# DLRM tower: prologue loads, Gram write-out and the top MLP rescheduled over the SP, ACT, PE and DVE queues

A Trainium2 kernel in raw Bass, reviewed for correctness before it was run.

## The reference

~~~python
import numpy as np
import jax
import jax.numpy as jnp
def _softmax(x, axis=-1):
    return jax.nn.softmax(x, axis=axis)
def _gelu(x):
    return jax.nn.gelu(x, approximate=True)
def _silu(x):
    return jax.nn.silu(x)
def _sigmoid(x):
    return jax.nn.sigmoid(x)
def _layernorm(x, axis=-1, eps=1e-05):
    m = jnp.mean(x, axis=axis, keepdims=True)
    v = jnp.var(x, axis=axis, keepdims=True)
    return (x - m) / jnp.sqrt(v + eps)
def _scatter_add(tgt, idx, src, axis=0):
    return tgt.at[idx].add(src)
def _segment_sum(src, seg, n):
    return jax.ops.segment_sum(src, seg, n)
kernel_name = 'mk_dlrm_tower_d1_rec_r8_bf24d7'
def setup_inputs(seed: int=0):
    np.random.seed(seed)
    _w = jnp.asarray
    def _rec_inputs():
        import jax
        import jax.numpy as jnp
        _tk = jax.random.key(seed)
        ids = jnp.stack([jax.random.randint(jax.random.fold_in(_tk, 200 + f), (512,), 0, v, jnp.int32) for f, v in enumerate([1000, 12500, 1250, 1250, 1250, 1250, 1000, 12500, 1000, 1250, 1000, 1000, 12500, 125000, 12500, 1000, 12500, 1000, 12500, 12500, 1000, 1000, 12500, 1000, 1000, 1250])], axis=1)
        tbl_0 = 0.05 * jax.random.normal(jax.random.fold_in(_tk, 500 + 0), (1000, 128), jnp.float32)
        tbl_1 = 0.05 * jax.random.normal(jax.random.fold_in(_tk, 500 + 1), (12500, 128), jnp.float32)
        tbl_2 = 0.05 * jax.random.normal(jax.random.fold_in(_tk, 500 + 2), (1250, 128), jnp.float32)
        tbl_3 = 0.05 * jax.random.normal(jax.random.fold_in(_tk, 500 + 3), (1250, 128), jnp.float32)
        tbl_4 = 0.05 * jax.random.normal(jax.random.fold_in(_tk, 500 + 4), (1250, 128), jnp.float32)
        tbl_5 = 0.05 * jax.random.normal(jax.random.fold_in(_tk, 500 + 5), (1250, 128), jnp.float32)
        tbl_6 = 0.05 * jax.random.normal(jax.random.fold_in(_tk, 500 + 6), (1000, 128), jnp.float32)
        tbl_7 = 0.05 * jax.random.normal(jax.random.fold_in(_tk, 500 + 7), (12500, 128), jnp.float32)
        tbl_8 = 0.05 * jax.random.normal(jax.random.fold_in(_tk, 500 + 8), (1000, 128), jnp.float32)
        tbl_9 = 0.05 * jax.random.normal(jax.random.fold_in(_tk, 500 + 9), (1250, 128), jnp.float32)
        tbl_10 = 0.05 * jax.random.normal(jax.random.fold_in(_tk, 500 + 10), (1000, 128), jnp.float32)
        tbl_11 = 0.05 * jax.random.normal(jax.random.fold_in(_tk, 500 + 11), (1000, 128), jnp.float32)
        tbl_12 = 0.05 * jax.random.normal(jax.random.fold_in(_tk, 500 + 12), (12500, 128), jnp.float32)
        tbl_13 = 0.05 * jax.random.normal(jax.random.fold_in(_tk, 500 + 13), (125000, 128), jnp.float32)
        tbl_14 = 0.05 * jax.random.normal(jax.random.fold_in(_tk, 500 + 14), (12500, 128), jnp.float32)
        tbl_15 = 0.05 * jax.random.normal(jax.random.fold_in(_tk, 500 + 15), (1000, 128), jnp.float32)
        tbl_16 = 0.05 * jax.random.normal(jax.random.fold_in(_tk, 500 + 16), (12500, 128), jnp.float32)
        tbl_17 = 0.05 * jax.random.normal(jax.random.fold_in(_tk, 500 + 17), (1000, 128), jnp.float32)
        tbl_18 = 0.05 * jax.random.normal(jax.random.fold_in(_tk, 500 + 18), (12500, 128), jnp.float32)
        tbl_19 = 0.05 * jax.random.normal(jax.random.fold_in(_tk, 500 + 19), (12500, 128), jnp.float32)
        tbl_20 = 0.05 * jax.random.normal(jax.random.fold_in(_tk, 500 + 20), (1000, 128), jnp.float32)
        tbl_21 = 0.05 * jax.random.normal(jax.random.fold_in(_tk, 500 + 21), (1000, 128), jnp.float32)
        tbl_22 = 0.05 * jax.random.normal(jax.random.fold_in(_tk, 500 + 22), (12500, 128), jnp.float32)
        tbl_23 = 0.05 * jax.random.normal(jax.random.fold_in(_tk, 500 + 23), (1000, 128), jnp.float32)
        tbl_24 = 0.05 * jax.random.normal(jax.random.fold_in(_tk, 500 + 24), (1000, 128), jnp.float32)
        tbl_25 = 0.05 * jax.random.normal(jax.random.fold_in(_tk, 500 + 25), (1250, 128), jnp.float32)
        _rk = jax.random.fold_in(_tk, 7)
        r_dense_features = -0.000520686 + 1.00062 * jax.random.normal(jax.random.fold_in(_rk, 101), (512, 128), jnp.float32)
        W_top1 = 0.0405887 * jax.random.normal(jax.random.fold_in(_tk, 801), (607, 512), jnp.float32)
        W_top2 = 0.0441942 * jax.random.normal(jax.random.fold_in(_tk, 802), (512, 256), jnp.float32)
        W_top3 = 0.0625 * jax.random.normal(jax.random.fold_in(_tk, 803), (256, 1), jnp.float32)
        b_top1 = jnp.zeros((512,), jnp.float32)
        b_top2 = jnp.zeros((256,), jnp.float32)
        return (r_dense_features, ids, tbl_0, tbl_1, tbl_2, tbl_3, tbl_4, tbl_5, tbl_6, tbl_7, tbl_8, tbl_9, tbl_10, tbl_11, tbl_12, tbl_13, tbl_14, tbl_15, tbl_16, tbl_17, tbl_18, tbl_19, tbl_20, tbl_21, tbl_22, tbl_23, tbl_24, tbl_25, W_top1, b_top1, W_top2, b_top2, W_top3)
    r_dense_features, ids, tbl_0, tbl_1, tbl_2, tbl_3, tbl_4, tbl_5, tbl_6, tbl_7, tbl_8, tbl_9, tbl_10, tbl_11, tbl_12, tbl_13, tbl_14, tbl_15, tbl_16, tbl_17, tbl_18, tbl_19, tbl_20, tbl_21, tbl_22, tbl_23, tbl_24, tbl_25, W_top1, b_top1, W_top2, b_top2, W_top3 = _rec_inputs()
    def _L0_rec_setup():
        import jax, jax.numpy as jnp
        import numpy as np
        NUM_SPARSE = 26
        EMBED_DIM = 128
        BATCH = 2048
        key = jax.random.key(seed)
        k1, k2 = jax.random.split(key)
        dense_features = jax.random.normal(k1, (BATCH, EMBED_DIM), dtype=jnp.float32)
        sparse_features = jax.random.normal(k2, (BATCH, NUM_SPARSE, EMBED_DIM), dtype=jnp.float32)
        return {'dense_features': dense_features, 'sparse_features': sparse_features}
    _L0_rec_all = _L0_rec_setup()
    _L0_rec_in = {k: v for k, v in _L0_rec_all.items() if k in ()}
    del _L0_rec_all
    return {'r_dense_features': r_dense_features, 'ids': ids, 'tbl_0': tbl_0, 'tbl_1': tbl_1, 'tbl_2': tbl_2, 'tbl_3': tbl_3, 'tbl_4': tbl_4, 'tbl_5': tbl_5, 'tbl_6': tbl_6, 'tbl_7': tbl_7, 'tbl_8': tbl_8, 'tbl_9': tbl_9, 'tbl_10': tbl_10, 'tbl_11': tbl_11, 'tbl_12': tbl_12, 'tbl_13': tbl_13, 'tbl_14': tbl_14, 'tbl_15': tbl_15, 'tbl_16': tbl_16, 'tbl_17': tbl_17, 'tbl_18': tbl_18, 'tbl_19': tbl_19, 'tbl_20': tbl_20, 'tbl_21': tbl_21, 'tbl_22': tbl_22, 'tbl_23': tbl_23, 'tbl_24': tbl_24, 'tbl_25': tbl_25, 'W_top1': W_top1, 'b_top1': b_top1, 'W_top2': W_top2, 'b_top2': b_top2, 'W_top3': W_top3}
def reference(r_dense_features, ids, tbl_0, tbl_1, tbl_2, tbl_3, tbl_4, tbl_5, tbl_6, tbl_7, tbl_8, tbl_9, tbl_10, tbl_11, tbl_12, tbl_13, tbl_14, tbl_15, tbl_16, tbl_17, tbl_18, tbl_19, tbl_20, tbl_21, tbl_22, tbl_23, tbl_24, tbl_25, W_top1, b_top1, W_top2, b_top2, W_top3):
    import jax
    import jax.numpy as jnp
    def _L0_rec_ref(dense_features, sparse_features):
        import jax, jax.numpy as jnp
        import numpy as np
        NUM_SPARSE = 26
        EMBED_DIM = 128
        BATCH = 2048
        F = NUM_SPARSE + 1
        combined = jnp.concatenate([dense_features[:, None, :], sparse_features], axis=1)
        interactions = jnp.einsum('bfd,bgd->bfg', combined, combined)
        iu, ju = jnp.triu_indices(F, k=1)
        interactions_flat = interactions[:, iu, ju]
        return jnp.concatenate([dense_features, interactions_flat], axis=1)
    e = jnp.stack([tbl_0[ids[:, 0]], tbl_1[ids[:, 1]], tbl_2[ids[:, 2]], tbl_3[ids[:, 3]], tbl_4[ids[:, 4]], tbl_5[ids[:, 5]], tbl_6[ids[:, 6]], tbl_7[ids[:, 7]], tbl_8[ids[:, 8]], tbl_9[ids[:, 9]], tbl_10[ids[:, 10]], tbl_11[ids[:, 11]], tbl_12[ids[:, 12]], tbl_13[ids[:, 13]], tbl_14[ids[:, 14]], tbl_15[ids[:, 15]], tbl_16[ids[:, 16]], tbl_17[ids[:, 17]], tbl_18[ids[:, 18]], tbl_19[ids[:, 19]], tbl_20[ids[:, 20]], tbl_21[ids[:, 21]], tbl_22[ids[:, 22]], tbl_23[ids[:, 23]], tbl_24[ids[:, 24]], tbl_25[ids[:, 25]]], axis=1)
    z = _L0_rec_ref(r_dense_features, e)
    z = z.reshape(z.shape[0], -1)
    h = jnp.concatenate([z, r_dense_features], axis=1)
    h = jnp.maximum(h @ W_top1 + b_top1, 0.0)
    h = jnp.maximum(h @ W_top2 + b_top2, 0.0)
    y = h @ W_top3
    return y
_drawn_inputs = setup_inputs
def setup_inputs(seed=0):
    import zlib
    import numpy as np
    out = dict(_drawn_inputs(seed))
    spreads = {'b_top1': (0.0, 0.1), 'b_top2': (0.0, 0.1)}
    factors = {}
    for name, (base, spread) in spreads.items():
        noise = np.random.default_rng([zlib.crc32(name.encode()), seed]).standard_normal(out[name].shape)
        drawn = base * np.exp(spread * noise) if base else spread * noise
        out[name] = jnp.asarray(drawn.astype(out[name].dtype))
    for name, factor in factors.items():
        out[name] = (out[name] * factor).astype(out[name].dtype)
    return out
~~~

## The kernel before

This version passed the check below.

~~~python
from contextlib import ExitStack
import concourse.bass as bass
from concourse import mybir
F32 = mybir.dt.float32
F32R = mybir.dt.float32r
I32 = mybir.dt.int32
ALU = mybir.AluOpType
ACT = mybir.ActivationFunctionType
P = 128
QUAD = 32
SLOTS_PER_BANK = 4
GROUP = P // QUAD
GROUPS_PER_BANK = 4
BLOCK_BANKS = 2
BLOCK = GROUPS_PER_BANK * BLOCK_BANKS
PICK_CHUNKS = 8
MAX_PICKED = 8
def dlrm_tower(nc, dense, ids, pick_ids, pick_tables, tables, w_pairs, w_dense, b1, w2, b2, w3, out):
    B, D = dense.shape
    NG = len(tables)
    NP, V, _ = pick_tables.shape
    PV = V // PICK_CHUNKS
    SLOTS = 1 + NG
    NF = SLOTS + NP
    ND = (NF - 1) // 2
    NW = NF + ND
    KP, KC, H1 = w_pairs.shape
    FC = NF // KC
    H2 = w2.shape[1]
    N1, N2 = H1 // P, H2 // P
    TILES = B // P
    QUARTETS = [list(range(s, min(s + SLOTS_PER_BANK, SLOTS))) for s in range(0, SLOTS, SLOTS_PER_BANK)]
    NQ = len(QUARTETS)
    BLOCKS = P // (GROUP * BLOCK)
    assert D == P and B == 512 and NF % 2 == 1 and NF <= QUAD and KP == FC * ND
    assert V % PICK_CHUNKS == 0 and PV <= P and NP % 2 == 0 and TILES % 2 == 0
    gram_dram = [nc.dram_tensor(f"gram_dram{i}", (NF, NW, P), F32, kind="Internal").ap() for i in range(2)]
    with ExitStack() as ctx:
        def sb(name, shape, dt=F32):
            return ctx.enter_context(nc.sbuf_tensor(name, shape, dt))
        def psum(name, shape):
            return ctx.enter_context(nc.psum_tensor(name, shape, F32))
        def sem(name):
            return ctx.enter_context(nc.semaphore(name))
        table = [sb(f"table{i}", [PV, PICK_CHUNKS, D]) for i in range(2)]
        table_hi = [sb(f"table_hi{i}", [PV, PICK_CHUNKS, D], F32R) for i in range(2)]
        table_lo = [sb(f"table_lo{i}", [PV, PICK_CHUNKS, D], F32R) for i in range(2)]
        wanted = [sb(f"wanted{i}", [PV, B], I32) for i in range(2)]
        row_number = sb("row_number", [PV, PICK_CHUNKS])
        distance = sb("distance", [PV, B])
        row_negated = sb("row_negated", [PV, 1])
        onehot = [sb(f"onehot{i}", [PV, PICK_CHUNKS, B], F32R) for i in range(2)]
        picked_t = sb("picked_t", [P, NP, B])
        ids_sb = sb("ids_sb", [P, TILES, NG], I32)
        rows = [sb(f"rows{i}", [P, SLOTS, D]) for i in range(2)]
        identity = sb("identity", [P, P])
        feat_t = [sb(f"feat_t{i}", [P, P, QUAD]) for i in range(2)]
        dense_t = sb("dense_t", [P, TILES, P])
        gram = [sb(f"gram{i}", [NF, NF, P]) for i in range(2)]
        pairs = [sb(f"pairs{i}", [KP, KC, P]) for i in range(2)]
        w_pairs_sb = sb("w_pairs_sb", [KP, KC, H1])
        w_dense_sb = sb("w_dense_sb", [P, 2, H1])
        w_dense_sum = sb("w_dense_sum", [P, H1])
        w2_sb = sb("w2_sb", [P, N1, H2])
        w3_sb = sb("w3_sb", [P, N2])
        b1_sb = sb("b1_sb", [P, N1])
        b2_sb = sb("b2_sb", [P, N2])
        h1 = sb("h1", [P, N1, P])
        h2 = sb("h2", [P, N2, P])
        y_all = sb("y_all", [1, B])
        transposed_ps = [psum(f"transposed_ps{i}", [P, SLOTS_PER_BANK, P]) for i in range(2)]
        gram_ps = [psum(f"gram_ps{i}", [P, BLOCK_BANKS, 512]) for i in range(2)]
        h1_ps = psum("h1_ps", [P, B])
        h2_ps = psum("h2_ps", [P, B])
        picked_ps = [h1_ps, h2_ps]
        table_loaded = [sem(f"table_loaded{i}") for i in range(2)]
        wanted_loaded = [sem(f"wanted_loaded{i}") for i in range(2)]
        row_number_made = sem("row_number_made")
        hi_made = sem("hi_made")
        lo_made = sem("lo_made")
        onehot_made = sem("onehot_made")
        row_negated_made = sem("row_negated_made")
        distance_made = sem("distance_made")
        last_onehot_made = sem("last_onehot_made")
        picked = sem("picked")
        picked_copied = sem("picked_copied")
        picked_placed = sem("picked_placed")
        ids_loaded = sem("ids_loaded")
        dense_loaded = [sem(f"dense_loaded{i}") for i in range(2)]
        weights_loaded = sem("weights_loaded")
        identity_zeroed = sem("identity_zeroed")
        identity_made = sem("identity_made")
        gathered = [[sem(f"gathered{i}_{f}") for f in range(NG)] for i in range(2)]
        transposed = sem("transposed")
        evacuated = sem("evacuated")
        pads_zeroed = sem("pads_zeroed")
        weights_summed = sem("weights_summed")
        dense_t_made = sem("dense_t_made")
        gram_done = sem("gram_done")
        gram_copied = sem("gram_copied")
        gram_written = sem("gram_written")
        pairs_read = [sem(f"pairs_read{i}") for i in range(2)]
        layer1_done = sem("layer1_done")
        layer2_done = sem("layer2_done")
        layer3_done = sem("layer3_done")
        h1_made = sem("h1_made")
        h2_made = sem("h2_made")
        y_made = sem("y_made")
        out_written = sem("out_written")
        def wait_after_first(engine, semaphore, count):
            if not isinstance(count, int) or count > 0:
                engine.wait_ge(semaphore, count)
        block = ctx.enter_context(nc.Block())
        N_WEIGHT_DMAS = 6
        @block.sync
        def _(sp):
            def load_table(kk, i):
                k = 2 * kk + i
                wait_after_first(sp, lo_made, k - 1)
                wait_after_first(sp, last_onehot_made, k - 1)
                sp.dma_start(wanted[i][:], pick_ids[bass.ds(k, 1), :].to_broadcast([PV, B])).then_inc(wanted_loaded[i], 16)
                sp.dma_start(table[i][:], pick_tables[bass.ds(k, 1), :, :].rearrange(
                    "o (p c) d -> p (o c) d", c=PICK_CHUNKS)).then_inc(table_loaded[i], 16)
            def load_dense(t):
                if t > 1:
                    sp.wait_ge(transposed, NQ * (t - 2) + 1)
                sp.dma_start(rows[t % 2][:, 0, :], dense[t * P:(t + 1) * P, :]).then_inc(dense_loaded[t % 2], 16)
            sp.dma_start(ids_sb[:], ids.rearrange("(t p) f -> p t f", p=P)).then_inc(ids_loaded, 16)
            load_table(0, 0)
            load_table(0, 1)
            load_dense(0)
            load_dense(1)
            with sp.Fori(1, NP // 2) as kk:
                load_table(kk, 0)
                load_table(kk, 1)
            sp.dma_start(w_pairs_sb[:], w_pairs).then_inc(weights_loaded, 16)
            sp.dma_start(w_dense_sb[:], w_dense).then_inc(weights_loaded, 16)
            sp.dma_start(w2_sb[:], w2.rearrange("(c p) n -> p c n", p=P)).then_inc(weights_loaded, 16)
            sp.dma_start(w3_sb[:], w3).then_inc(weights_loaded, 16)
            sp.dma_start(b1_sb[:], b1).then_inc(weights_loaded, 16)
            sp.dma_start(b2_sb[:], b2).then_inc(weights_loaded, 16)
            for t in range(TILES):
                i = t % 2
                if t + 2 < TILES:
                    load_dense(t + 2)
                sp.wait_ge(gram_copied, BLOCKS * (t + 1))
                sp.dma_start(gram_dram[i][:, 0:NF, :], gram[i][:, :, :]).then_inc(gram_written, 16)
                sp.dma_start(gram_dram[i][:, NF:NW, :], gram[i][:, 0:ND, :]).then_inc(gram_written, 16)
                sp.wait_ge(gram_written, 32 * (t + 1))
                for c in range(KC):
                    src = bass.AP(tensor=gram_dram[i].tensor, offset=gram_dram[i].offset + (c * FC * (NW + 1) + 1) * P,
                                  ap=[[(NW + 1) * P, FC], [P, ND], [1, P]])
                    sp.dma_start(pairs[i][:, c, :], src).then_inc(pairs_read[i], 16)
            sp.wait_ge(y_made, TILES)
            sp.dma_start(out, y_all[:]).then_inc(out_written, 16)
            sp.wait_ge(out_written, 16)
        @block.gpsimd
        def _(pool):
            pool.iota(row_number[:], [[1, PICK_CHUNKS]], base=0, channel_multiplier=PICK_CHUNKS,
                      allow_small_or_imprecise_dtypes=True).then_inc(row_number_made, 1)
            pool.memset(identity[:], 0.0).then_inc(identity_zeroed, 1)
            pool.wait_ge(identity_zeroed, 1)
            pool.affine_select(out=identity[:], in_=identity[:], compare_op=ALU.not_equal, fill=1.0, base=0,
                               pattern=[[-1, P]], channel_multiplier=1).then_inc(identity_made, 1)
            pool.wait_ge(ids_loaded, 16)
            for t in range(TILES):
                for f in range(NG):
                    q = (f + 1) // SLOTS_PER_BANK
                    if t > 1 and (f == 0 or (f + 1) % SLOTS_PER_BANK == 0):
                        pool.wait_ge(transposed, NQ * (t - 2) + q + 1)
                    pool.indirect_dma_start(
                        rows[t % 2][:, f + 1, :], None, tables[f],
                        bass.IndirectOffsetOnAxis(ap=ids_sb[:, t, f:f + 1], axis=0)).then_inc(gathered[t % 2][f], 16)
        @block.tensor
        def _(pe):
            def pick(kk, i):
                k = 2 * kk + i
                wait_after_first(pe, picked_copied, k - 1)
                pe.wait_ge(hi_made, k + 1)
                for c in range(PICK_CHUNKS):
                    if c < PICK_CHUNKS - 1:
                        pe.wait_ge(onehot_made, (PICK_CHUNKS - 1) * k + c + 1)
                    else:
                        pe.wait_ge(last_onehot_made, k + 1)
                    nc.tensor.matmul(picked_ps[i][:], table_hi[i][:, c, :], onehot[i][:, c, :], start=c == 0, stop=False)
                pe.wait_ge(lo_made, k + 1)
                for c in range(PICK_CHUNKS):
                    last = nc.tensor.matmul(picked_ps[i][:], table_lo[i][:, c, :], onehot[i][:, c, :],
                                            start=False, stop=c == PICK_CHUNKS - 1)
                last.then_inc(picked, 1)
            def transpose_quartet(t, q):
                m = NQ * t + q
                if m > 1:
                    pe.wait_ge(evacuated, m - 1)
                for n, slot in enumerate(QUARTETS[q]):
                    if slot == 0:
                        pe.wait_ge(dense_loaded[t % 2], 16 * (t // 2 + 1))
                    else:
                        pe.wait_ge(gathered[t % 2][slot - 1], 16 * (t // 2 + 1))
                    last = nc.tensor.transpose(transposed_ps[m % 2][:, n, :], rows[t % 2][:, slot, :], identity[:])
                last.then_inc(transposed, 1)
            def gram_block(t, k):
                if k == 0:
                    pe.wait_ge(evacuated, NQ * (t + 1))
                    pe.wait_ge(picked_placed, t + 2)
                if BLOCKS * t + k > 1:
                    pe.wait_ge(gram_copied, BLOCKS * t + k - 1)
                for g in range(BLOCK):
                    s = GROUP * (BLOCK * k + g)
                    bank, r = divmod(g, GROUPS_PER_BANK)
                    last = nc.tensor.matmul(
                        gram_ps[k % 2][:, bank, r * GROUP * NF:(r + 1) * GROUP * NF],
                        feat_t[t % 2][:, s:s + GROUP, :], feat_t[t % 2][:, s:s + GROUP, 0:NF], start=True, stop=True)
                last.then_inc(gram_done, 1)
            def layer1(t):
                pe.wait_ge(dense_t_made, t + 1)
                pe.wait_ge(pairs_read[t % 2], 16 * KC * (t // 2 + 1))
                for n in range(N1):
                    cols = slice(n * P, (n + 1) * P)
                    nc.tensor.matmul(h1_ps[:, cols], w_dense_sum[:, cols], dense_t[:, t, :], start=True, stop=False)
                    for c in range(KC):
                        last = nc.tensor.matmul(h1_ps[:, cols], w_pairs_sb[:, c, cols], pairs[t % 2][:, c, :],
                                                start=False, stop=c == KC - 1)
                last.then_inc(layer1_done, 1)
            def layer2(t):
                pe.wait_ge(h1_made, t + 1)
                if t > 0:
                    pe.wait_ge(y_made, t)
                for m in range(N2):
                    for n in range(N1):
                        last = nc.tensor.matmul(h2_ps[:, m * P:(m + 1) * P], w2_sb[:, n, m * P:(m + 1) * P],
                                                h1[:, n, :], start=n == 0, stop=n == N1 - 1)
                last.then_inc(layer2_done, 1)
            def layer3(t):
                pe.wait_ge(h2_made, t + 1)
                for m in range(N2):
                    last = nc.tensor.matmul(h2_ps[0:1, N2 * P:(N2 + 1) * P], w3_sb[:, m:m + 1], h2[:, m, :],
                                            start=m == 0, stop=m == N2 - 1)
                last.then_inc(layer3_done, 1)
            pick(0, 0)
            pick(0, 1)
            with pe.Fori(1, NP // 2 - 1) as kk:
                pick(kk, 0)
                pick(kk, 1)
            pe.wait_ge(identity_made, 1)
            for q in range(NQ):
                transpose_quartet(0, q)
            pick(NP // 2 - 1, 0)
            pick(NP // 2 - 1, 1)
            pe.wait_ge(pads_zeroed, 2)
            for t in range(TILES):
                if t > 1:
                    layer2(t - 2)
                gram_block(t, 0)
                if t > 1:
                    layer3(t - 2)
                gram_block(t, 1)
                if t + 1 < TILES:
                    transpose_quartet(t + 1, 0)
                gram_block(t, 2)
                if t + 1 < TILES:
                    transpose_quartet(t + 1, 1)
                gram_block(t, 3)
                if t + 1 < TILES:
                    transpose_quartet(t + 1, 2)
                if t == 1:
                    pe.wait_ge(weights_loaded, 16 * N_WEIGHT_DMAS)
                    pe.wait_ge(weights_summed, 1)
                if t > 0:
                    layer1(t - 1)
                if t + 1 < TILES:
                    for q in range(3, NQ):
                        transpose_quartet(t + 1, q)
            layer2(TILES - 2)
            layer3(TILES - 2)
            layer1(TILES - 1)
            layer2(TILES - 1)
            layer3(TILES - 1)
        @block.vector
        def _(dve):
            def prepare_pick(kk, i):
                k = 2 * kk + i
                wait_after_first(dve, picked, k - 1)
                dve.wait_ge(wanted_loaded[i], 16 * (kk + 1))
                for c in range(PICK_CHUNKS - 1):
                    dve.tensor_scalar(onehot[i][:, c, :], wanted[i][:], row_number[:, c:c + 1], None,
                                      ALU.is_equal).then_inc(onehot_made, 1)
                dve.wait_ge(hi_made, k + 1)
                dve.tensor_tensor(table_lo[i][:], table[i][:], table_hi[i][:].bitcast(F32), ALU.subtract).then_inc(lo_made, 1)
            def place_picked(t, first, end):
                dve.tensor_copy(feat_t[t % 2][:, :, SLOTS + first:SLOTS + end].rearrange("d s f -> d f s"),
                                picked_t[:, first:end, t * P:(t + 1) * P]).then_inc(picked_placed, 1)
            def copy_dense(t):
                dve.wait_ge(evacuated, NQ * t + 1)
                dve.tensor_copy(dense_t[:, t, :], feat_t[t % 2][:, :, 0]).then_inc(dense_t_made, 1)
            dve.wait_ge(row_number_made, 1)
            dve.tensor_scalar(row_negated[:], row_number[:, PICK_CHUNKS - 1:PICK_CHUNKS], -1.0, None, ALU.mult).then_inc(row_negated_made, 1)
            prepare_pick(0, 0)
            dve.memset(feat_t[0][:, :, NF:QUAD], 0.0).then_inc(pads_zeroed, 1)
            dve.memset(feat_t[1][:, :, NF:QUAD], 0.0).then_inc(pads_zeroed, 1)
            prepare_pick(0, 1)
            with dve.Fori(1, NP // 2) as kk:
                prepare_pick(kk, 0)
                prepare_pick(kk, 1)
            copy_dense(0)
            dve.wait_ge(picked_copied, NP - 2)
            place_picked(0, 0, NP - 2)
            dve.wait_ge(picked_copied, NP)
            place_picked(0, NP - 2, NP)
            dve.wait_ge(weights_loaded, 16 * N_WEIGHT_DMAS)
            dve.tensor_tensor(w_dense_sum[:], w_dense_sb[:, 0, :], w_dense_sb[:, 1, :], ALU.add).then_inc(weights_summed, 1)
            for t in range(1, TILES):
                if t > 1:
                    dve.wait_ge(gram_done, BLOCKS * (t - 1))
                    dve.wait_ge(dense_t_made, t - 1)
                place_picked(t, 0, NP)
                for q, slots in enumerate(QUARTETS):
                    m = NQ * t + q
                    dve.wait_ge(transposed, m + 1)
                    dve.tensor_copy(feat_t[t % 2][:, :, slots[0]:slots[-1] + 1].rearrange("d s f -> d f s"),
                                    transposed_ps[m % 2][:, 0:len(slots), :]).then_inc(evacuated, 1)
                copy_dense(t)
        @block.scalar
        def _(act):
            def high_part(kk, i):
                act.wait_ge(table_loaded[i], 16 * (kk + 1))
                nc.scalar.copy(table_hi[i][:], table[i][:]).then_inc(hi_made, 1)
            def last_onehot(kk, i):
                k = 2 * kk + i
                wait_after_first(act, last_onehot_made, k)
                act.wait_ge(wanted_loaded[i], 16 * (kk + 1))
                nc.scalar.activation(distance[:], wanted[i][:], ACT.Abs, bias=row_negated[:]).then_inc(distance_made, 1)
                act.wait_ge(distance_made, k + 1)
                nc.scalar.activation(onehot[i][:, PICK_CHUNKS - 1, :], distance[:], ACT.Relu, bias=1.0,
                                     scale=-1.0).then_inc(last_onehot_made, 1)
            def copy_picked(k, i):
                act.wait_ge(picked, k + 1)
                nc.scalar.copy(picked_t[:, bass.ds(k, 1), :], picked_ps[i][:]).then_inc(picked_copied, 1)
            def copy_gram(t, k):
                act.wait_ge(gram_done, BLOCKS * t + k + 1)
                ps = gram_ps[k % 2][:, :, 0:GROUPS_PER_BANK * GROUP * NF].rearrange(
                    "p b (r s g) -> p b r s g", r=GROUPS_PER_BANK, s=GROUP)
                to = gram[t % 2][:, :, GROUP * BLOCK * k:GROUP * BLOCK * (k + 1)].rearrange(
                    "f g (b r s) -> f b r s g", b=BLOCK_BANKS, s=GROUP)
                for s in range(GROUP):
                    last = nc.scalar.copy(to[:, :, :, s, :], ps[QUAD * s:QUAD * s + NF, :, :, s, :])
                last.then_inc(gram_copied, 1)
            def relu1(t):
                act.wait_ge(layer1_done, t + 1)
                for n in range(N1):
                    last = nc.scalar.activation(h1[:, n, :], h1_ps[:, n * P:(n + 1) * P], ACT.Relu, bias=b1_sb[:, n:n + 1])
                last.then_inc(h1_made, 1)
            def relu2(t):
                act.wait_ge(layer2_done, t + 1)
                for m in range(N2):
                    last = nc.scalar.activation(h2[:, m, :], h2_ps[:, m * P:(m + 1) * P], ACT.Relu, bias=b2_sb[:, m:m + 1])
                last.then_inc(h2_made, 1)
            def copy_y(t):
                act.wait_ge(layer3_done, t + 1)
                nc.scalar.copy(y_all[:, t * P:(t + 1) * P], h2_ps[0:1, N2 * P:(N2 + 1) * P]).then_inc(y_made, 1)
            act.wait_ge(row_negated_made, 1)
            last_onehot(0, 0)
            high_part(0, 0)
            last_onehot(0, 1)
            high_part(0, 1)
            with act.Fori(0, NP // 2 - 1) as kk:
                for i in range(2):
                    copy_picked(2 * kk + i, i)
                    high_part(kk + 1, i)
                    last_onehot(kk + 1, i)
            for q, slots in enumerate(QUARTETS):
                act.wait_ge(transposed, q + 1)
                nc.scalar.copy(feat_t[0][:, :, slots[0]:slots[-1] + 1].rearrange("d s f -> d f s"),
                               transposed_ps[q % 2][:, 0:len(slots), :]).then_inc(evacuated, 1)
            copy_picked(NP - 2, 0)
            copy_picked(NP - 1, 1)
            act.wait_ge(weights_loaded, 16 * N_WEIGHT_DMAS)
            for t in range(TILES):
                if t > 1:
                    relu2(t - 2)
                copy_gram(t, 0)
                if t > 1:
                    copy_y(t - 2)
                for k in range(1, BLOCKS):
                    copy_gram(t, k)
                if t > 0:
                    relu1(t - 1)
            relu2(TILES - 2)
            copy_y(TILES - 2)
            relu1(TILES - 1)
            relu2(TILES - 1)
            copy_y(TILES - 1)
def kernel(**inputs):
    import numpy as np
    import concourse.bacc as bacc
    from concourse.bass_utils import run_bass_kernel_spmd
    ids = np.asarray(inputs["ids"])
    dense = np.ascontiguousarray(inputs["r_dense_features"])
    B, NS = ids.shape
    D = dense.shape[1]
    NF = NS + 1
    ND = (NF - 1) // 2
    KC = 3
    tables = [np.asarray(inputs[f"tbl_{n}"]) for n in range(NS)]
    picked = [n for n in range(NS) if tables[n].shape[0] == 1000][:MAX_PICKED]
    gathered = [n for n in range(NS) if n not in picked]
    feature = np.array([0] + [n + 1 for n in gathered + picked])
    first, second = np.triu_indices(NF, k=1)
    row_of = np.zeros((NF, NF), np.int64)
    row_of[first, second] = row_of[second, first] = D + np.arange(len(first))
    f = np.arange(NF)[:, None]
    order = row_of[feature[f], feature[(f + 1 + np.arange(ND)[None, :]) % NF]].reshape(KC, -1)
    w1 = np.asarray(inputs["W_top1"])
    arrays = {
        "dense": dense,
        "ids": np.ascontiguousarray(ids[:, gathered]),
        "pick_ids": np.ascontiguousarray(ids[:, picked].T),
        "pick_tables": np.stack([tables[n] for n in picked]),
        "w_pairs": np.ascontiguousarray(w1[order].transpose(1, 0, 2)),
        "w_dense": np.ascontiguousarray(np.stack([w1[:D], w1[D + len(first):]], axis=1)),
        "b1": np.ascontiguousarray(np.asarray(inputs["b_top1"]).reshape(-1, P).T),
        "w2": np.ascontiguousarray(inputs["W_top2"]),
        "b2": np.ascontiguousarray(np.asarray(inputs["b_top2"]).reshape(-1, P).T),
        "w3": np.ascontiguousarray(np.asarray(inputs["W_top3"]).reshape(-1, P).T),
    }
    for n in gathered:
        arrays[f"tbl_{n}"] = np.ascontiguousarray(tables[n])
    nc = bacc.Bacc("TRN2", target_bir_lowering=False, num_devices=1)
    ap = {n: nc.dram_tensor(n, a.shape, mybir.dt.from_np(a.dtype), kind="ExternalInput").ap()
          for n, a in arrays.items()}
    out = nc.dram_tensor("out", (1, B), F32, kind="ExternalOutput").ap()
    dlrm_tower(nc, ap["dense"], ap["ids"], ap["pick_ids"], ap["pick_tables"], [ap[f"tbl_{n}"] for n in gathered],
               ap["w_pairs"], ap["w_dense"], ap["b1"], ap["w2"], ap["b2"], ap["w3"], out)
    result = run_bass_kernel_spmd(nc, [arrays], core_ids=[0])
    return result.results[0]["out"].reshape(B, 1)
~~~

## The change

The change shortens the start-up and the per-tile tail. The first picked table and its ids load from the ACT queue in parallel with SP, the pad memsets move ahead, and ACT makes the negated row numbers itself. The duplicated Gram rows go to DRAM from the ACT queue while SP writes the main block. Layer 1 starts on the dense product and then consumes each pair chunk as its own DMA lands, and layers 2 and 3 of tile 1 move behind the Gram blocks of tile 3.

~~~diff
--- before.py
+++ after.py
@@ -98,9 +98,9 @@
         dense_t_made = sem("dense_t_made")
         gram_done = sem("gram_done")
         gram_copied = sem("gram_copied")
         gram_written = sem("gram_written")
-        pairs_read = [sem(f"pairs_read{i}") for i in range(2)]
+        pairs_read = [[sem(f"pairs_read{i}_{c}") for c in range(KC)] for i in range(2)]
         layer1_done = sem("layer1_done")
         layer2_done = sem("layer2_done")
         layer3_done = sem("layer3_done")
         h1_made = sem("h1_made")
@@ -125,9 +125,8 @@
                 if t > 1:
                     sp.wait_ge(transposed, NQ * (t - 2) + 1)
                 sp.dma_start(rows[t % 2][:, 0, :], dense[t * P:(t + 1) * P, :]).then_inc(dense_loaded[t % 2], 16)
             sp.dma_start(ids_sb[:], ids.rearrange("(t p) f -> p t f", p=P)).then_inc(ids_loaded, 16)
-            load_table(0, 0)
             load_table(0, 1)
             load_dense(0)
             load_dense(1)
             with sp.Fori(1, NP // 2) as kk:
@@ -144,14 +143,13 @@
                 if t + 2 < TILES:
                     load_dense(t + 2)
                 sp.wait_ge(gram_copied, BLOCKS * (t + 1))
                 sp.dma_start(gram_dram[i][:, 0:NF, :], gram[i][:, :, :]).then_inc(gram_written, 16)
-                sp.dma_start(gram_dram[i][:, NF:NW, :], gram[i][:, 0:ND, :]).then_inc(gram_written, 16)
                 sp.wait_ge(gram_written, 32 * (t + 1))
                 for c in range(KC):
                     src = bass.AP(tensor=gram_dram[i].tensor, offset=gram_dram[i].offset + (c * FC * (NW + 1) + 1) * P,
                                   ap=[[(NW + 1) * P, FC], [P, ND], [1, P]])
-                    sp.dma_start(pairs[i][:, c, :], src).then_inc(pairs_read[i], 16)
+                    sp.dma_start(pairs[i][:, c, :], src).then_inc(pairs_read[i][c], 16)
             sp.wait_ge(y_made, TILES)
             sp.dma_start(out, y_all[:]).then_inc(out_written, 16)
             sp.wait_ge(out_written, 16)
         @block.gpsimd
@@ -213,15 +211,18 @@
                         feat_t[t % 2][:, s:s + GROUP, :], feat_t[t % 2][:, s:s + GROUP, 0:NF], start=True, stop=True)
                 last.then_inc(gram_done, 1)
             def layer1(t):
                 pe.wait_ge(dense_t_made, t + 1)
-                pe.wait_ge(pairs_read[t % 2], 16 * KC * (t // 2 + 1))
                 for n in range(N1):
                     cols = slice(n * P, (n + 1) * P)
-                    nc.tensor.matmul(h1_ps[:, cols], w_dense_sum[:, cols], dense_t[:, t, :], start=True, stop=False)
-                    for c in range(KC):
+                    nc.tensor.matmul(h1_ps[:, cols], w_dense_sum[:, cols], dense_t[:, t, :],
+                                     start=n == 0, stop=False, skip_group_check=True)
+                for c in range(KC):
+                    pe.wait_ge(pairs_read[t % 2][c], 16 * (t // 2 + 1))
+                    for n in range(N1):
+                        cols = slice(n * P, (n + 1) * P)
                         last = nc.tensor.matmul(h1_ps[:, cols], w_pairs_sb[:, c, cols], pairs[t % 2][:, c, :],
-                                                start=False, stop=c == KC - 1)
+                                                start=False, stop=c == KC - 1, skip_group_check=True)
                 last.then_inc(layer1_done, 1)
             def layer2(t):
                 pe.wait_ge(h1_made, t + 1)
                 if t > 0:
@@ -248,13 +249,13 @@
             pick(NP // 2 - 1, 0)
             pick(NP // 2 - 1, 1)
             pe.wait_ge(pads_zeroed, 2)
             for t in range(TILES):
-                if t > 1:
-                    layer2(t - 2)
+                if t == 2:
+                    layer2(0)
                 gram_block(t, 0)
-                if t > 1:
-                    layer3(t - 2)
+                if t == 2:
+                    layer3(0)
                 gram_block(t, 1)
                 if t + 1 < TILES:
                     transpose_quartet(t + 1, 0)
                 gram_block(t, 2)
@@ -265,8 +266,11 @@
                     transpose_quartet(t + 1, 2)
                 if t == 1:
                     pe.wait_ge(weights_loaded, 16 * N_WEIGHT_DMAS)
                     pe.wait_ge(weights_summed, 1)
+                if t == 3:
+                    layer2(1)
+                    layer3(1)
                 if t > 0:
                     layer1(t - 1)
                 if t + 1 < TILES:
                     for q in range(3, NQ):
@@ -292,13 +296,12 @@
                                 picked_t[:, first:end, t * P:(t + 1) * P]).then_inc(picked_placed, 1)
             def copy_dense(t):
                 dve.wait_ge(evacuated, NQ * t + 1)
                 dve.tensor_copy(dense_t[:, t, :], feat_t[t % 2][:, :, 0]).then_inc(dense_t_made, 1)
+            for i in range(2):
+                dve.memset(feat_t[i][:, :, NF:QUAD], 0.0).then_inc(pads_zeroed, 1)
             dve.wait_ge(row_number_made, 1)
-            dve.tensor_scalar(row_negated[:], row_number[:, PICK_CHUNKS - 1:PICK_CHUNKS], -1.0, None, ALU.mult).then_inc(row_negated_made, 1)
             prepare_pick(0, 0)
-            dve.memset(feat_t[0][:, :, NF:QUAD], 0.0).then_inc(pads_zeroed, 1)
-            dve.memset(feat_t[1][:, :, NF:QUAD], 0.0).then_inc(pads_zeroed, 1)
             prepare_pick(0, 1)
             with dve.Fori(1, NP // 2) as kk:
                 prepare_pick(kk, 0)
                 prepare_pick(kk, 1)
@@ -357,33 +360,49 @@
                 last.then_inc(h2_made, 1)
             def copy_y(t):
                 act.wait_ge(layer3_done, t + 1)
                 nc.scalar.copy(y_all[:, t * P:(t + 1) * P], h2_ps[0:1, N2 * P:(N2 + 1) * P]).then_inc(y_made, 1)
+            act.dma_start(wanted[0][:], pick_ids[0:1, :].to_broadcast([PV, B])).then_inc(wanted_loaded[0], 16)
+            act.dma_start(table[0][:], pick_tables[0].rearrange("(p c) d -> p c d", c=PICK_CHUNKS)).then_inc(table_loaded[0], 16)
+            act.wait_ge(row_number_made, 1)
+            nc.scalar.activation(row_negated[:], row_number[:, PICK_CHUNKS - 1:PICK_CHUNKS], ACT.Copy,
+                                 scale=-1.0).then_inc(row_negated_made, 1)
             act.wait_ge(row_negated_made, 1)
+            high_part(0, 0)
             last_onehot(0, 0)
-            high_part(0, 0)
+            high_part(0, 1)
             last_onehot(0, 1)
-            high_part(0, 1)
-            with act.Fori(0, NP // 2 - 1) as kk:
+            with act.Fori(0, NP // 2 - 2) as kk:
                 for i in range(2):
                     copy_picked(2 * kk + i, i)
                     high_part(kk + 1, i)
                     last_onehot(kk + 1, i)
+            copy_picked(NP - 4, 0)
+            copy_picked(NP - 3, 1)
+            high_part(NP // 2 - 1, 0)
+            last_onehot(NP // 2 - 1, 0)
             for q, slots in enumerate(QUARTETS):
                 act.wait_ge(transposed, q + 1)
                 nc.scalar.copy(feat_t[0][:, :, slots[0]:slots[-1] + 1].rearrange("d s f -> d f s"),
                                transposed_ps[q % 2][:, 0:len(slots), :]).then_inc(evacuated, 1)
+            high_part(NP // 2 - 1, 1)
+            last_onehot(NP // 2 - 1, 1)
             copy_picked(NP - 2, 0)
             copy_picked(NP - 1, 1)
             act.wait_ge(weights_loaded, 16 * N_WEIGHT_DMAS)
             for t in range(TILES):
-                if t > 1:
-                    relu2(t - 2)
+                if t == 2:
+                    relu2(0)
                 copy_gram(t, 0)
-                if t > 1:
-                    copy_y(t - 2)
+                if t == 2:
+                    copy_y(0)
                 for k in range(1, BLOCKS):
                     copy_gram(t, k)
+                act.wait_ge(gram_copied, BLOCKS * (t + 1))
+                act.dma_start(gram_dram[t % 2][:, NF:NW, :], gram[t % 2][:, 0:ND, :]).then_inc(gram_written, 16)
+                if t == 3:
+                    relu2(1)
+                    copy_y(1)
                 if t > 0:
                     relu1(t - 1)
             relu2(TILES - 2)
             copy_y(TILES - 2)
~~~

## The check

The check is the build for the chip, then a run in the instruction-level simulator with its race detector on. The run must end, and the outputs must be finite and agree with the reference within bounds. The ways it can end:

A. it passes
B. a data race: two accesses to the same memory (SBUF, PSUM or DRAM) that nothing orders, a PSUM bank conflict among them
C. a semaphore race: a wait that different increments can meet, or an increment or clear that is not ordered with a wait and can change what the wait sees
D. deadlock or hang: instructions wait on each other for ever, whether the build finds the cycle, the simulator stops, or the run times out
E. NaN or inf turns up in an output or on the way
F. wrong values: finite, but they differ from the reference by more than the check allows
G. a read of memory that was never written or still holds another tile's data, or an access out of bounds
H. the build refuses the kernel: no space, an operand or instruction that the hardware rules do not allow, or a check of the builder such as low-precision accumulation
I. the chip stops the program with an error

## The review, before the run

Sizes: NG=18, NP=8, SLOTS=19, NF=27, ND=13, NW=40, KC=3, NQ=5, TILES=4, BLOCKS=4.

**1. `gram_written` (least trust).** Before, SP issued both DRAM writes of a tile and then waited, so no later increment could exist at the wait. Now SP issues one and ACT the other: `act.dma_start(gram_dram[t % 2][:, NF:NW, :], ...).then_inc(gram_written, 16)`. SP still waits `gram_written, 32 * (t + 1)`. The sum is right: 16 from each queue per tile, 128 after four tiles.

What matters is whether ACT's DMA of tile t+1 is held until SP has passed its wait of tile t.
- At t=1 ACT runs `copy_gram(1, 0..3)`, waits for its own `gram_copied` 8, and issues the DMA. `relu1(0)`, the first step that depends on the pairs, comes after it.
- The copies need `gram_done` 5..8. PE's `gram_block(1, *)` waits on `evacuated`, `picked_placed` and `gram_copied`, and `layer1(0)` is issued after `gram_block(1, 3)`.
- `load_dense(2)` precedes SP's wait, so it gives no order either.

So SP's wait for 32 can be met by ACT(0)+ACT(1) = 16+16 with SP(0) still in flight, or by a mixture of partial counts. SP would then read `gram_dram[0]` rows that have not landed.

The same gap recurs. ACT(2) is not behind the wait for 64, since `relu1(1)` follows that DMA. ACT(3) is not behind the wait for 96. Normal timing hides this, because sixteen ACT copies separate the two DMAs, but no edge enforces it. The Trainium skill's DMA page warns of exactly this for two in-flight DMAs sharing a semaphore. A detector that asks which increments can meet a wait should object.

**2. `pairs_read[i][c]`.** One DMA per semaphore per tile; PE waits 16, then 32. Tile 2's loads follow `gram_copied` 12, after `relu2(0)`, after `layer1(0)`. Tile 3's follow `relu1(1)` at the end of ACT's t=2. Safe.

**3. `gram`, `gram_dram`, `pairs` reuse.** `copy_gram(2, *)` follows `relu2(0)`, and `copy_gram(3, *)` follows `relu1(1)`. Both imply that the older tile's pairs were read. This is sound only as far as item 1 is.

**4. `h1_ps`.** It is one bank of 512 fp32. `start=n == 0` clears the whole bank's written bits, so n=1..3 overwrite and the later chunks accumulate. The Trainium skill's PSUM page names this idiom as valid on trn2. `layer1(t)` follows `layer2(t-1)`, which waited `h1_made`, so the old ReLU read is finished. The last pick's read is closed by `picked_copied` through `picked_placed`.

**5. `h2_ps`, `h1`, `h2`.** `layer2(1)` waits `h1_made` 2 and `y_made` 1. `relu2(1)`, `copy_y(1)`, `relu1(2)` match PE's `layer2(1)`, `layer3(1)`, `layer1(2)`. No cycle.

**6. Prologue.** `wanted_loaded[0]` and `table_loaded[0]` get their first 16 from ACT. SP's next load into that slot waits `lo_made` 1 and `last_onehot_made` 1, which imply both earlier waits passed. Safe. `row_negated` is made by a Copy with `scale=-1.0` after `row_number_made`, then waited. Safe.

**7. Pick counts on ACT.** The loop copies picks 0..3 and prepares 2..5. The tail copies 4 and 5, prepares 6, evacuates five quartets, prepares 7, and copies 6 and 7. PE transposes before pick 6, and nothing there needs pick 7. `table_hi` and `onehot` rewrites follow `picked` 5 and 6. No deadlock.

**8. `evacuated`.** ACT gives 5, then DVE continues only after `picked_copied` 8. Ordered.

**9. Pads.** The memsets touch columns 27..31 only, and PE waits `pads_zeroed` 2.

**10. Build.** Tile shapes and SBUF use are unchanged; there are four more semaphores. `pick_tables[0]` rearranged gives [125, 8, 128].

Chances: A 16%, B 7%, C 68%, D 2%, E 1%, F 3%, G 1%, H 2%, I 0%.

Forecast: C.

## The result

The version failed with a semaphore race.

~~~text
SemaphoreRace: Activation (I-1298) increments semaphore 163:gram_written from 48 to 64 and is not ordered after SP (I-105)'s wait for it >= 32, which can be met by SP (I-103) (incremented it to 16), Activation (I-1276) (incremented it to 32) and also by Activation (I-1276) (incremented it to 32) and this update: on hardware the wait may pass after either.
~~~

## The repair

A later version passed the same check. Against the failing version:

~~~diff
--- before.py
+++ after.py
@@ -98,7 +98,8 @@
         dense_t_made = sem("dense_t_made")
         gram_done = sem("gram_done")
         gram_copied = sem("gram_copied")
-        gram_written = sem("gram_written")
+        gram_written = [sem(f"gram_written{i}") for i in range(2)]
+        repeats_written = [sem(f"repeats_written{i}") for i in range(2)]
         pairs_read = [[sem(f"pairs_read{i}_{c}") for c in range(KC)] for i in range(2)]
         layer1_done = sem("layer1_done")
         layer2_done = sem("layer2_done")
@@ -143,8 +144,9 @@
                 if t + 2 < TILES:
                     load_dense(t + 2)
                 sp.wait_ge(gram_copied, BLOCKS * (t + 1))
-                sp.dma_start(gram_dram[i][:, 0:NF, :], gram[i][:, :, :]).then_inc(gram_written, 16)
-                sp.wait_ge(gram_written, 32 * (t + 1))
+                sp.dma_start(gram_dram[i][:, 0:NF, :], gram[i][:, :, :]).then_inc(gram_written[i], 16)
+                sp.wait_ge(gram_written[i], 16 * (t // 2 + 1))
+                sp.wait_ge(repeats_written[i], 16 * (t // 2 + 1))
                 for c in range(KC):
                     src = bass.AP(tensor=gram_dram[i].tensor, offset=gram_dram[i].offset + (c * FC * (NW + 1) + 1) * P,
                                   ap=[[(NW + 1) * P, FC], [P, ND], [1, P]])
@@ -398,7 +400,7 @@
                 for k in range(1, BLOCKS):
                     copy_gram(t, k)
                 act.wait_ge(gram_copied, BLOCKS * (t + 1))
-                act.dma_start(gram_dram[t % 2][:, NF:NW, :], gram[t % 2][:, 0:ND, :]).then_inc(gram_written, 16)
+                act.dma_start(gram_dram[t % 2][:, NF:NW, :], gram[t % 2][:, 0:ND, :]).then_inc(repeats_written[t % 2], 16)
                 if t == 3:
                     relu2(1)
                     copy_y(1)
~~~

## Why

**The fault.** Two queues increment one semaphore, and only one of them is held by the wait. SP writes the main Gram block with `.then_inc(gram_written, 16)` and then runs `sp.wait_ge(gram_written, 32 * (t + 1))`. ACT writes the repeated rows with `act.dma_start(gram_dram[t % 2][:, NF:NW, :], gram[t % 2][:, 0:ND, :]).then_inc(gram_written, 16)`. The wait compares a sum, so it cannot tell which tile a share came from.

**The message, counted out.**
- A wait for 32 exists only at t=0, so I-105 holds SP's wait for tile 0.
- The two increments it is meant for are SP's for tile 0 (I-103, to 16) and ACT's for tile 0 (I-1276, to 32).
- I-1298 is ACT's write for tile 1. Between the two ACT writes lie `copy_gram(1, 0..3)`, each one wait and four copies, then the wait on `gram_copied`. That is 20 + 1 steps, and the DMA is the 22nd; 1298 − 1276 = 22. This takes one number per wait and copy.
- I-1298 took the count from 48 to 64. The share from 32 to 48 is not named; by the code it is SP's write for tile 1. In the simulated order SP's wait had therefore already passed. The objection is to the missing order, not to a wrong value seen in that run.

Nothing makes I-1298 come after I-105. ACT reaches it through `gram_done` 5 to 8. PE's `gram_block(1, k)` waits on `evacuated`, `picked_placed` and `gram_copied`, none of which depends on SP's wait. The first ACT step that does is `relu1(0)`: it needs `layer1_done`, hence `pairs_read[0][c]`, hence the loads behind the wait. It stands after the tile 1 DMA. So ACT(0) + ACT(1) = 32 can open the wait while SP's tile 0 write is still in flight. Before the change SP issued both writes itself, and program order held the next tile's increments back.

**The repair.** It is a cure.
- `repeats_written[t % 2]` takes only ACT's writes, alternating by tile parity. Tile 1's write can no longer feed tile 0's wait. The next write on the same semaphore is two tiles later. ACT(2) follows `relu1(0)`, and ACT(3) follows `relu1(1)`; each implies that SP passed the wait of the older tile of that parity.
- `gram_written[i]` takes only SP's writes, and SP waits for each one before issuing the next. Every wait on these semaphores now has one possible set of increments.

The parity on ACT's semaphore is the essential part. By the code, one `repeats_written` for all tiles would keep the race, since ACT(1) could still feed the wait for tile 0 (not run). The parity on SP's own semaphore is not needed for order (not run). A shared pair indexed by parity, with a wait of `32 * (t // 2 + 1)`, would also appear ordered (not run).

No hunk of the repair is unrelated. It leaves the split `pairs_read`, the `skip_group_check` accumulation, the prologue on ACT and the moved layers alone, and the version passed with them.

## On a chip

It could do harm on a chip: SP could load `pairs` from `gram_dram` rows that its own write had not yet landed, giving wrong numbers without an error. The Trainium skill's page "DMA: Bandwidth & Descriptors" reports stale data on trn2 when two in-flight DMAs share a semaphore, because shares of the later one fill the count for the earlier. The sixteen ACT copies between the two ACT writes should make it unlikely, but nothing shown measures how often it would happen.

## The review in hindsight

The review was right, and its first item decided it. It asked "whether ACT's DMA of tile t+1 is held until SP has passed its wait of tile t". It then followed ACT's path at t=1 and found that `relu1(0)`, the first step that depends on the pairs, stands after the DMA. Its arithmetic, "ACT(0)+ACT(1) = 16+16 with SP(0) still in flight", is the second way of meeting the wait that the tool names.

It also did not let the correct total (128 after four tiles) or the favourable timing stand in for an order.

The further gaps it lists, ACT(2) against the wait for 64 and ACT(3) against the wait for 96, follow from the code in the same way. The tool's message names only the first, so no run confirms them separately.

## What to carry to other kernels

When a DMA moves to another queue but keeps its semaphore, check more than the total. For each wait, list every increment that could reach the count, and show that those of later trips cannot stand in for the ones it is meant for, as when they are issued only after the wait has passed. Program order on the old queue may have been the only thing that ensured it. If the later increment cannot be shown to follow the wait, one cure is to separate the increments, as here by queue and by buffer, and make the same check again for each new semaphore: here the two in alternation still rely on the write two trips later following the older wait.
